# The cross-engine step order of the pipelined attention and FFN block

A Trainium2 kernel in raw Bass, reviewed for correctness before it was run.

## The reference

~~~python
import numpy as np
import jax
import jax.numpy as jnp
def _softmax(x, axis=-1):
    return jax.nn.softmax(x, axis=axis)
def _gelu(x):
    return jax.nn.gelu(x, approximate=True)
def _silu(x):
    return jax.nn.silu(x)
def _sigmoid(x):
    return jax.nn.sigmoid(x)
def _layernorm(x, axis=-1, eps=1e-05):
    m = jnp.mean(x, axis=axis, keepdims=True)
    v = jnp.var(x, axis=axis, keepdims=True)
    return (x - m) / jnp.sqrt(v + eps)
def _scatter_add(tgt, idx, src, axis=0):
    return tgt.at[idx].add(src)
def _segment_sum(src, seg, n):
    return jax.ops.segment_sum(src, seg, n)
kernel_name = 'mk_sandwich_d1_jaxref_r4_1d79c3'
def setup_inputs(seed: int=0):
    np.random.seed(seed)
    _w = jnp.asarray
    def _L0_attn_setup():
        import jax, jax.numpy as jnp
        import numpy as np
        B, S, D = (4, 512, 256)
        DK, DV = (256, 256)
        key = jax.random.key(seed)
        ks = jax.random.split(key, 5)
        x = jax.random.normal(ks[0], (B, S, D), dtype=jnp.float32)
        scale = 1.0 / np.sqrt(D)
        Wq = jax.random.normal(ks[1], (D, DK), dtype=jnp.float32) * scale
        Wk = jax.random.normal(ks[2], (D, DK), dtype=jnp.float32) * scale
        Wv = jax.random.normal(ks[3], (D, DV), dtype=jnp.float32) * scale
        Wo = jax.random.normal(ks[4], (DV, DV), dtype=jnp.float32) * (1.0 / np.sqrt(DV))
        return {'x': x, 'Wq': Wq, 'Wk': Wk, 'Wv': Wv, 'Wo': Wo}
    _L0_attn_in = _L0_attn_setup()
    def _L0_ffn_setup():
        import jax, jax.numpy as jnp
        import numpy as np
        NUM_OPS, B, T, D = (8, 8, 128, 256)
        key = jax.random.key(seed)
        k1, k2, k3, k4 = jax.random.split(key, 4)
        x = jax.random.normal(k1, (B, T, D), dtype=jnp.float32)
        W = jax.random.normal(k2, (NUM_OPS, D, D), dtype=jnp.float32) * 0.02
        b = jnp.zeros((NUM_OPS, D), dtype=jnp.float32)
        logits = 0.001 * jax.random.normal(k3, (NUM_OPS,), dtype=jnp.float32)
        u = jax.random.uniform(k4, (NUM_OPS,), dtype=jnp.float32, minval=1e-06, maxval=1.0 - 1e-06)
        return {'x': x, 'W': W, 'b': b, 'logits': logits, 'u': u}
    _L0_ffn_in = _L0_ffn_setup()
    _d = {'L0_attn_x': _L0_attn_in['x'], 'L0_attn_Wq': _L0_attn_in['Wq'], 'L0_attn_Wk': _L0_attn_in['Wk'], 'L0_attn_Wv': _L0_attn_in['Wv'], 'L0_attn_Wo': _L0_attn_in['Wo'], 'L0_ffn_W': _L0_ffn_in['W'], 'L0_ffn_b': _L0_ffn_in['b'], 'L0_ffn_logits': _L0_ffn_in['logits'], 'L0_ffn_u': _L0_ffn_in['u']}
    _x0 = _d['L0_attn_x']
    _d['L0_attn_x'] = jax.random.normal(jax.random.fold_in(jax.random.key(seed), 1), (8, 1024, 256), dtype=_x0.dtype)
    del _x0
    return _d
def reference(L0_attn_x, L0_attn_Wq, L0_attn_Wk, L0_attn_Wv, L0_attn_Wo, L0_ffn_W, L0_ffn_b, L0_ffn_logits, L0_ffn_u):
    def _L0_attn_ref(x, Wq, Wk, Wv, Wo):
        import jax, jax.numpy as jnp
        import numpy as np
        B, S, D = (4, 512, 256)
        DK, DV = (256, 256)
        dim_k = Wq.shape[1]
        q = x @ Wq
        k = x @ Wk
        v = x @ Wv
        scores = jnp.einsum('bsd,btd->bst', q, k)
        m_inf = -jnp.finfo(scores.dtype).max
        causal_mask = jnp.triu(jnp.ones((q.shape[1], q.shape[1]), dtype=bool), k=1)
        scores = jnp.where(causal_mask[None, :, :], m_inf, scores)
        attn = jax.nn.softmax(scores * dim_k ** (-0.5), axis=-1)
        out = jnp.einsum('bst,btv->bsv', attn, v) @ Wo
        return out
    def _L0_ffn_ref(x, W, b, logits, u):
        import jax, jax.numpy as jnp
        import numpy as np
        NUM_OPS, B, T, D = (8, 8, 128, 256)
        gumbel = -jnp.log(-jnp.log(u))
        idx = jnp.argmax(jax.nn.log_softmax(logits) + gumbel)
        out = jnp.einsum('btd,de->bte', x, W[idx]) + b[idx]
        return out
    x = L0_attn_x
    x = x + _layernorm(_L0_attn_ref(_layernorm(x, axis=-1), L0_attn_Wq, L0_attn_Wk, L0_attn_Wv, L0_attn_Wo), axis=-1)
    x = x + _layernorm(_L0_ffn_ref(_layernorm(x, axis=-1), L0_ffn_W, L0_ffn_b, L0_ffn_logits, L0_ffn_u), axis=-1)
    return x
_drawn_inputs = setup_inputs
def setup_inputs(seed=0):
    import zlib
    import numpy as np
    out = dict(_drawn_inputs(seed))
    spreads = {'L0_ffn_b': (0.0, 0.1)}
    factors = {}
    for name, (base, spread) in spreads.items():
        noise = np.random.default_rng([zlib.crc32(name.encode()), seed]).standard_normal(out[name].shape)
        drawn = base * np.exp(spread * noise) if base else spread * noise
        out[name] = jnp.asarray(drawn.astype(out[name].dtype))
    for name, factor in factors.items():
        out[name] = (out[name] * factor).astype(out[name].dtype)
    return out
~~~

## The kernel before

This version deadlocked:

~~~text
DeadlockException: Deadlock detected!
simulate(): machine quiescent with 39 timeline(s) still parked — deadlock:
  core 0 I-1207: parked on SemWait { wait: SyncWait { sync_type: semaphore, id: 108, ant_name: Some("hi_ready"), wait_mode: sem_ge_imm, wait_value: Some(31), wait_reg: None }, receive_overhead_ns: 7 }
  core 0 I-1209: parked on DeviceAcquire { device: Engine { engine: DVE, component: WAIT_STAGE }, role: OTHER, parts: DeviceParts { mask: 65535, mode: 0 } }
  core 0 I-1211: parked on DeviceAcquire { device: Engine { engine: DVE, component: WAIT_STAGE }, role: OTHER, parts: DeviceParts { mask: 65535, mode: 0 } }
  core 0 I-1212: parked on DeviceAcquire { device: Engine { engine: DVE, component: WAIT_STAGE }, role: OTHER, parts: DeviceParts { mask: 65535, mode: 0 } }
  core 0 I-1214: parked on DeviceAcquire { device: Engine { engine: DVE, component: WAIT_STAGE }, role: OTHER, parts: DeviceParts { mask: 65535, mode: 0 } }
  core 0 I-1216: parked on DeviceAcquire { device: Engine { engine: DVE, component: WAIT_STAGE }, role: OTHER, parts: DeviceParts { mask: 65535, mode: 0 } }
  core 0 I-1218: parked on DeviceAcquire { device: Engine { engine: DVE, component: WAIT_STAGE }, role: OTHER, parts: DeviceParts { mask: 65535, mode: 0 } }
  core 0 I-1220: parked on DeviceAcquire { device: Engine { engine: DVE, component: WAIT_STAGE }, role: OTHER, parts: DeviceParts { mask: 65535, mode: 0 } }
[cut]
~~~

~~~python
import concourse.bass as bass
from concourse import mybir
from contextlib import ExitStack
def sandwich_block_kernel(
    nc: bass.Bass,
    x: bass.AP,
    Wq: bass.AP,
    Wk: bass.AP,
    Wv: bass.AP,
    Wo: bass.AP,
    ffn_W: bass.AP,
    ffn_b: bass.AP,
    ffn_logits: bass.AP,
    ffn_u: bass.AP,
    out: bass.AP,
):
    f32 = mybir.dt.float32
    f32r = mybir.dt.float32r
    bf16 = mybir.dt.bfloat16
    u32 = mybir.dt.uint32
    ALU = mybir.AluOpType
    ACT = mybir.ActivationFunctionType
    AX = mybir.AxisListType
    B, S, D = x.shape
    NOPS = ffn_W.shape[0]
    PART = 128
    KC = D // PART
    NT = S // PART
    NP = NT // 2
    BANK = 512
    NB = 4
    VW = D + 2
    EPS = 1e-5
    MASKED = -1e30
    WVO_LINKS, SETUP_LINKS = 7, 15
    PAR = NT * D
    ORDER = """S0 M0 S1 M1 E0 V0 E1 T0 S2 M2 V1 E2 L0 T1 S3 O0 H0 M3 C0 V2 E3 R0 T2 O1 C1 S4 M4 V3 R1 E4 T3 O2 C2 N0
        S5 M5 R2 Y0 E5 T4 O3 C3 L1 S6 M6 H1 R3 F0 E6 T5 N1 Q0 O4 U0 C4 L2 S7 M7 H2 R4 Z0 T6 Y1 E7 O5 C5 L3 X0 H3 X1 R5 F1
        N2 Q1 O6 U1 C6 T7 X2 X3 R6 Z1 Y2 O7 G0 C7 F2 G1 R7 N3 Q2 U2 G2 Z2 Y3 G3 F3 Q3 U3 Z3"""
    def order(last):
        steps = [(w[0], int(w[1:])) for w in ORDER.split()]
        return [s for s in steps if not (last and s[0] in "LHXG")]
    def t_groups(i):
        n = i + 1
        return [(0, n)] if n <= 4 else [(0, (n + 1) // 2), ((n + 1) // 2, n)]
    def pieces(i):
        w = (i + 1) * PART
        return (1, w) if w <= BANK else (2, w // 2)
    def jobs_of(steps):
        for kind, n in steps:
            if kind == "T":
                for g in range(len(t_groups(n))):
                    yield (kind, n, g)
            elif kind in "VOYFXG":
                yield (kind, n, 0)
    SPLIT = "TVYXG"
    BEFORE = [(w[0], int(w[1]), 0) for w in "X0 X1 A0 X2 X3 A1 G0 G1 G2 G3".split()]
    def is_split(job):
        return job[0] in SPLIT or job[:2] == ("A", 0)
    def places(jobs, job0, split0):
        found, splits = {}, split0
        for at, j in enumerate(jobs):
            splits += is_split(j)
            found[j] = (job0 + at, splits)
        return found
    before = places(BEFORE, 0, 0)
    JOB0, SPLIT0 = len(BEFORE), sum(map(is_split, BEFORE))
    full, final = (places(jobs_of(order(last)), JOB0, SPLIT0) for last in (False, True))
    PER, SPER = len(full), sum(map(is_split, full))
    assert PER % NB == 0
    class Job:
        def __init__(self, b, last, kind, n, g=0):
            place, splits = (final if last else full)[(kind, n, g)]
            self.bank = place % NB
            self.used = place // NB + b * (PER // NB)
            self.splits = splits + b * SPER
    class Before:
        def __init__(self, kind, n):
            place, self.splits = before[(kind, n, 0)]
            self.bank, self.used = place % NB, place // NB
    def g_job(b, n):
        return Before("G", n) if isinstance(b, int) and b == 0 else Job(b - 1, False, "G", n)
    x_rows = x.rearrange("b (t p) d -> b p t d", p=PART)
    out_rows = out.rearrange("b (t p) d -> b p t d", p=PART)
    ctx = ExitStack()
    with ctx:
        def sb(name, shape, dt=f32):
            return ctx.enter_context(nc.sbuf_tensor(name, shape, dt))
        def pb(name, shape, dt=f32):
            return ctx.enter_context(nc.psum_tensor(name, shape, dt))
        def sem(name):
            return ctx.enter_context(nc.semaphore(name))
        x_sb = sb("x_sb", [PART, 2 * PAR])
        xn = sb("xn", [PART, NT, D])
        xT_hi = sb("xT_hi", [PART, KC, S], f32r)
        xT_lo = sb("xT_lo", [PART, KC, S], f32r)
        g_hi = sb("g_hi", [PART, KC, S], f32r)
        g_lo = sb("g_lo", [PART, KC, S], f32r)
        v_hi = sb("v_hi", [PART, NT, VW], f32r)
        v_lo = sb("v_lo", [PART, NT, VW], f32r)
        probs = sb("probs", [PART, 2, S])
        pT_hi = sb("pT_hi", [PART, 2, S], f32r)
        pT_lo = sb("pT_lo", [PART, 2, S], f32r)
        y = sb("y", [PART, NT, D])
        yn = sb("yn", [PART, 2, 2, D])
        yT_hi = sb("yT_hi", [PART, 2, KC, 2 * PART], f32r)
        yT_lo = sb("yT_lo", [PART, 2, KC, 2 * PART], f32r)
        f_sb = sb("f_sb", [PART, 2, 2, D])
        out_sb = sb("out_sb", [PART, NP, 2, D])
        squares_junk = sb("squares_junk", [PART, 2, NT, D], bf16)
        neg_max = sb("neg_max", [PART, NT])
        x_stats = sb("x_stats", [PART, NT, 6])
        x_mv = sb("x_mv", [PART, NT, 2])
        x_ve = sb("x_ve", [PART, NT])
        x_nm = sb("x_nm", [PART, NT])
        x_rstd = sb("x_rstd", [PART, NT])
        x_shift = sb("x_shift", [PART, NT])
        o_ss = sb("o_ss", [PART, NT])
        o_ez = sb("o_ez", [PART, NT])
        o_ve = sb("o_ve", [PART, NT])
        o_rstd = sb("o_rstd", [PART, NT])
        y_stats = sb("y_stats", [PART, NT, 6])
        y_mv = sb("y_mv", [PART, NT, 2])
        y_ve = sb("y_ve", [PART, NT])
        y_rstd = sb("y_rstd", [PART, NT])
        f_ss = sb("f_ss", [PART, NT])
        f_ve = sb("f_ve", [PART, NT])
        f_rstd = sb("f_rstd", [PART, NT])
        minus_half = sb("minus_half", [PART, NT])
        wq = sb("wq", [PART, KC, D])
        wk = sb("wk", [PART, KC, D])
        wv = sb("wv", [PART, KC, D])
        wo = sb("wo", [PART, KC, D])
        wT = sb("wT", [PART, 3, KC, D])
        a_hi = sb("a_hi", [PART, KC, D], f32r)
        a_lo = sb("a_lo", [PART, KC, D], f32r)
        wvo = sb("wvo", [PART, KC, D])
        wvo_hi = sb("wvo_hi", [PART, KC, D], f32r)
        wvo_lo = sb("wvo_lo", [PART, KC, D], f32r)
        wf = sb("wf", [PART, KC, D])
        wf_hi = sb("wf_hi", [PART, KC, D], f32r)
        wf_lo = sb("wf_lo", [PART, KC, D], f32r)
        bias = sb("bias", [PART, D])
        row_sum = sb("row_sum", [PART, 5])
        row_mean = sb("row_mean", [PART, 5])
        ident = sb("ident", [PART, PART])
        ident_b = sb("ident_b", [PART, PART], bf16)
        mask_b = sb("mask_b", [PART, PART], bf16)
        logits = sb("logits", [1, NOPS])
        noise_u = sb("noise_u", [1, NOPS])
        log_u = sb("log_u", [1, NOPS])
        neg_gumbel = sb("neg_gumbel", [1, NOPS])
        exp_logits = sb("exp_logits", [1, NOPS])
        lse = sb("lse", [1, 3])
        noisy = sb("noisy", [1, NOPS])
        top8 = sb("top8", [1, 8])
        chosen = sb("chosen", [1, 8], u32)
        score = pb("score", [PART, 2, 2, BANK])
        bank = [pb(f"bank{i}", [PART, BANK]) for i in range(NB)]
        bank_full = [sem(f"bank_full{i}") for i in range(NB)]
        bank_drained = [sem(f"bank_drained{i}") for i in range(NB)]
        hi_ready = sem("hi_ready")
        scores_ready = sem("scores_ready")
        max_ready = sem("max_ready")
        probs_ready = sem("probs_ready")
        o_squares = sem("o_squares")
        o_ve_ready = sem("o_ve_ready")
        o_rstd_ready = sem("o_rstd_ready")
        y_mv_ready = sem("y_mv_ready")
        y_ve_ready = sem("y_ve_ready")
        yn_ready = sem("yn_ready")
        f_squares = sem("f_squares")
        f_ve_ready = sem("f_ve_ready")
        f_rstd_ready = sem("f_rstd_ready")
        out_ready = sem("out_ready")
        out_sent = [sem(f"out_sent{i}") for i in range(NP)]
        x_loaded = [sem(f"x_loaded{i}") for i in range(NP)]
        x_mv_ready = sem("x_mv_ready")
        x_ve_ready = sem("x_ve_ready")
        x_shift_ready = sem("x_shift_ready")
        xn_ready = sem("xn_ready")
        wq_loaded = sem("wq_loaded")
        wk_loaded = sem("wk_loaded")
        wv_loaded = sem("wv_loaded")
        wo_loaded = sem("wo_loaded")
        choice_loaded = sem("choice_loaded")
        wf_loaded = sem("wf_loaded")
        memsets = sem("memsets")
        consts_ready = sem("consts_ready")
        w_transposed = sem("w_transposed")
        wT_ready = sem("wT_ready")
        setup_steps = sem("setup_steps")
        choice_act = sem("choice_act")
        choice_dve = sem("choice_dve")
        chosen_ready = sem("chosen_ready")
        block = ctx.enter_context(nc.Block())
        def cols(bk, n=BANK):
            return bank[bk][:, 0:n]
        def x_tile(b, t, n=1):
            return x_sb[:, bass.ds((b % 2) * PAR + t * D, n * D)]
        @block.sync
        def _(sp):
            def load_x(b, p, parity_at):
                sp.dma_start(x_sb[:, bass.ds(parity_at + 2 * p * D, 2 * D)],
                             x_rows[b, :, 2 * p:2 * p + 2, :]).then_inc(x_loaded[p], 16)
            def store(b, p):
                sp.wait_ge(out_ready, b * NP + p + 1)
                sp.dma_start(out_rows[b, :, 2 * p:2 * p + 2, :], out_sb[:, p]).then_inc(out_sent[p], 16)
            def weight(w_sb, w_dram, loaded):
                sp.dma_start(w_sb[:, :, :], w_dram.rearrange("(k p) n -> p k n", p=PART)).then_inc(loaded, 16)
            load_x(0, 0, 0)
            load_x(0, 1, 0)
            weight(wq, Wq, wq_loaded)
            weight(wk, Wk, wk_loaded)
            load_x(0, 2, 0)
            load_x(0, 3, 0)
            weight(wv, Wv, wv_loaded)
            weight(wo, Wo, wo_loaded)
            sp.wait_ge(chosen_ready, 1)
            op = sp.value_load(chosen[0:1, 0:1], min_val=0, max_val=NOPS - 1)
            sp.dma_start(wf[:, :, :], ffn_W[bass.ds(op, 1), :, :].rearrange("o (k p) n -> p (o k) n", p=PART)
                         ).then_inc(wf_loaded, 16)
            sp.dma_start(bias[:, :], ffn_b[bass.ds(op, 1), :].broadcast_to([PART, D])).then_inc(wf_loaded, 16)
            for p in range(NP):
                sp.wait_ge(x_loaded[p], 16)
                load_x(1, p, PAR)
            for p in range(NP):
                store(0, p)
            with sp.Fori(1, B - 1) as b:
                for p in range(NP):
                    added = Job(b - 1, False, "O", 2 * p + 1)
                    sp.wait_ge(bank_drained[added.bank], added.used + 1)
                    load_x(b + 1, p, ((b + 1) % 2) * PAR)
                for p in range(NP):
                    store(b, p)
            for p in range(NP):
                store(B - 1, p)
            for p in range(NP):
                sp.wait_ge(out_sent[p], 16 * B)
        @block.gpsimd
        def _(pool):
            nc.gpsimd.memset(ident[:, :], 0.0)
            nc.gpsimd.memset(ident_b[:, :], 0.0)
            nc.gpsimd.memset(mask_b[:, :], 0.0).then_inc(memsets, 1)
            pool.wait_ge(memsets, 1)
            for eye in (ident, ident_b):
                nc.gpsimd.affine_select(out=eye[:, :], in_=eye[:, :], compare_op=ALU.not_equal, fill=1.0, base=0,
                                        pattern=[[-1, PART]], channel_multiplier=1)
            nc.gpsimd.affine_select(out=mask_b[:, :], in_=mask_b[:, :], compare_op=ALU.is_ge, fill=MASKED, base=0,
                                    pattern=[[-1, PART]], channel_multiplier=1).then_inc(consts_ready, 1)
            nc.gpsimd.memset(minus_half[:, :], -0.5)
            for half, one in ((v_hi, 1.0), (v_lo, 0.0)):
                nc.gpsimd.memset(half[:, :, D:D + 1].bitcast(f32), one)
                last = nc.gpsimd.memset(half[:, :, D + 1:D + 2].bitcast(f32), 0.0)
            last.then_inc(memsets, 1)
            pool.wait_ge(memsets, 2)
            def rstd(dst, ve, n0, n1):
                return nc.gpsimd.tensor_tensor(dst[:, n0:n1], ve[:, n0:n1], minus_half[:, n0:n1], ALU.pow)
            def x_scales(b, p):
                pool.wait_ge(x_ve_ready, b * NP + p + 1)
                rstd(x_rstd, x_ve, 2 * p, 2 * p + 2)
                pool.drain()
                nc.gpsimd.tensor_tensor(x_shift[:, 2 * p:2 * p + 2], x_nm[:, 2 * p:2 * p + 2],
                                        x_rstd[:, 2 * p:2 * p + 2], ALU.mult).then_inc(x_shift_ready, 1)
            def sequence(b, last_one=False):
                for kind, n in order(last_one):
                    if kind == "L":
                        x_scales(b + 1, n)
                    elif kind == "C":
                        pool.wait_ge(o_ve_ready, b * NT + n + 1)
                        rstd(o_rstd, o_ve, n, n + 1).then_inc(o_rstd_ready, 1)
                    elif kind == "N":
                        pool.wait_ge(y_ve_ready, b * NP + n + 1)
                        rstd(y_rstd, y_ve, 2 * n, 2 * n + 2)
                        pool.drain()
                        for t in (2 * n, 2 * n + 1):
                            last = nc.gpsimd.tensor_scalar(yn[:, n % 2, t % 2, :], y[:, t, :], y_mv[:, t, 0:1],
                                                           y_rstd[:, t:t + 1], ALU.subtract, ALU.mult)
                        last.then_inc(yn_ready, 1)
                    elif kind == "U":
                        pool.wait_ge(f_ve_ready, b * NP + n + 1)
                        rstd(f_rstd, f_ve, 2 * n, 2 * n + 2).then_inc(f_rstd_ready, 1)
            for p in range(NP):
                x_scales(0, p)
            sequence(0)
            with pool.Fori(1, B - 1) as b:
                sequence(b)
            sequence(B - 1, True)
        @block.scalar
        def _(act):
            act.dma_start(logits[:, :], ffn_logits[None, :]).then_inc(choice_loaded, 16)
            act.dma_start(noise_u[:, :], ffn_u[None, :]).then_inc(choice_loaded, 16)
            act.wait_ge(choice_loaded, 32)
            nc.scalar.activation(log_u[:, :], noise_u[:, :], ACT.Ln).then_inc(choice_act, 1)
            act.wait_ge(choice_act, 1)
            nc.scalar.activation(neg_gumbel[:, :], log_u[:, :], ACT.Ln, scale=-1.0)
            act.wait_ge(choice_dve, 1)
            nc.scalar.activation(exp_logits[:, :], logits[:, :], ACT.Exp, bias=lse[:, 0:1],
                                 accum_out=lse[:, 1:2]).then_inc(choice_act, 1)
            act.wait_ge(choice_act, 2)
            nc.scalar.activation(lse[:, 2:3], lse[:, 1:2], ACT.Ln).then_inc(choice_act, 1)
            def round_hi(job, dst, src):
                act.wait_ge(bank_full[job.bank], job.used + 1)
                nc.scalar.activation(dst, src, ACT.Identity).then_inc(hi_ready, 1)
            def x_hi(job, p):
                round_hi(job, xT_hi[:, :, 2 * p * PART:2 * (p + 1) * PART],
                         cols(job.bank).rearrange("p (k s) -> p k s", k=KC))
            def g_hi_quarter(job, n):
                c, m = n // 2, n % 2
                round_hi(job, g_hi[:, m, c * BANK:(c + 1) * BANK], cols(job.bank))
            def normalise_x(b, p):
                act.wait_ge(x_shift_ready, b * NP + p + 1)
                for t in (2 * p, 2 * p + 1):
                    last = nc.scalar.activation(xn[:, t, :], x_tile(b, t), ACT.Identity, bias=x_shift[:, t:t + 1],
                                                scale=x_rstd[:, t:t + 1])
                last.then_inc(xn_ready, 1)
            normalise_x(0, 0)
            normalise_x(0, 1)
            for kind, n, _g in BEFORE:
                if kind == "A" and n == 0:
                    normalise_x(0, 2)
                    normalise_x(0, 3)
                if kind == "X":
                    x_hi(Before("X", n), n)
                elif kind == "G":
                    g_hi_quarter(Before("G", n), n)
                elif n == 0:
                    job = Before("A", 0)
                    act.wait_ge(bank_full[job.bank], job.used + 1)
                    nc.scalar.activation(a_hi[:, :, :], cols(job.bank).rearrange("p (m n) -> p m n", m=KC),
                                         ACT.Identity, scale=float(D) ** -0.5).then_inc(hi_ready, 1)
            def sequence(b, last_one=False):
                def at(kind, n, g=0):
                    return Job(b, last_one, kind, n, g)
                for kind, n in order(last_one):
                    if kind == "E":
                        act.wait_ge(max_ready, b * NT + n + 1)
                        h, w = pieces(n)
                        nc.scalar.activation(probs[:, n % 2, 0:h * w].rearrange("p (h w) -> p h w", h=h),
                                             score[:, n % 2, 0:h, 0:w], ACT.Exp,
                                             bias=neg_max[:, n:n + 1]).then_inc(probs_ready, 1)
                    elif kind == "T":
                        for g, (t0, t1) in enumerate(t_groups(n)):
                            job = at("T", n, g)
                            round_hi(job, pT_hi[:, n % 2, t0 * PART:t1 * PART], cols(job.bank, (t1 - t0) * PART))
                    elif kind == "V":
                        job = at("V", n)
                        round_hi(job, v_hi[:, 2 * n:2 * n + 2, 0:D],
                                 cols(job.bank).rearrange("p (t d) -> p t d", t=2))
                    elif kind == "Y":
                        job = at("Y", n)
                        round_hi(job, yT_hi[:, n % 2, :, :], cols(job.bank).rearrange("p (k s) -> p k s", k=KC))
                    elif kind == "H":
                        normalise_x(b + 1, n)
                    elif kind == "X":
                        x_hi(at("X", n), n)
                    elif kind == "G":
                        g_hi_quarter(at("G", n), n)
                    elif kind == "O":
                        job = at("O", n)
                        act.wait_ge(bank_full[job.bank], job.used + 1)
                        nc.scalar.activation(squares_junk[:, 0, n, :], cols(job.bank, D), ACT.Square,
                                             accum_out=o_ss[:, n:n + 1])
                        nc.scalar.activation(o_ez[:, n:n + 1], bank[job.bank][:, D:D + 1], ACT.Square,
                                             scale=EPS ** 0.5).then_inc(o_squares, 1)
                    elif kind == "Q":
                        job = at("F", n)
                        act.wait_ge(bank_drained[job.bank], job.used + 1)
                        for t in range(2):
                            last = nc.scalar.activation(squares_junk[:, 1, 2 * n + t, :], f_sb[:, n % 2, t, :], ACT.Square,
                                                        accum_out=f_ss[:, 2 * n + t:2 * n + t + 1])
                        last.then_inc(f_squares, 1)
            sequence(0)
            with act.Fori(1, B - 1) as b:
                sequence(b)
            sequence(B - 1, True)
        @block.vector
        def _(dve):
            links = [0]
            def link(ins):
                links[0] += 1
                ins.then_inc(setup_steps, 1)
                dve.wait_ge(setup_steps, links[0])
            def subtract_lo(job, dst, hi, src):
                dve.wait_ge(hi_ready, job.splits)
                nc.vector.tensor_tensor(dst, src, hi.bitcast(f32), ALU.subtract).then_inc(bank_drained[job.bank], 1)
            def x_lo(job, p):
                here = slice(2 * p * PART, 2 * (p + 1) * PART)
                subtract_lo(job, xT_lo[:, :, here], xT_hi[:, :, here], cols(job.bank).rearrange("p (k s) -> p k s", k=KC))
            def g_lo_quarter(job, n):
                m, here = n % 2, slice(n // 2 * BANK, (n // 2 + 1) * BANK)
                subtract_lo(job, g_lo[:, m, here], g_hi[:, m, here], cols(job.bank))
            def x_statistics(b, p):
                dve.wait_ge(x_loaded[p], 16 * (b + 1))
                for t in (2 * p, 2 * p + 1):
                    nc.vector.bn_stats(x_stats[:, t, :], x_tile(b, t))
                dve.drain()
                for t in (2 * p, 2 * p + 1):
                    last = nc.vector.bn_aggr(x_mv[:, t, :], x_stats[:, t, :])
                last.then_inc(x_mv_ready, 1)
                dve.wait_ge(x_mv_ready, b * NP + p + 1)
                nc.vector.tensor_scalar(x_nm[:, 2 * p:2 * p + 2], x_mv[:, 2 * p:2 * p + 2, 0], -1.0, None, ALU.mult)
                nc.vector.tensor_scalar(x_ve[:, 2 * p:2 * p + 2], x_mv[:, 2 * p:2 * p + 2, 1], EPS, None,
                                        ALU.add).then_inc(x_ve_ready, 1)
            def centre(w, n):
                link(nc.vector.reduce_sum(row_sum[:, n:n + KC], w, AX.X))
                link(nc.vector.tensor_scalar(row_mean[:, n:n + KC], row_sum[:, n:n + KC], 1.0 / D, None, ALU.mult))
            def split(w, hi, lo):
                link(nc.vector.tensor_copy(hi[:, :, :], w[:, :, :]))
                link(nc.vector.tensor_tensor(lo[:, :, :], w[:, :, :], hi[:, :, :].bitcast(f32), ALU.subtract))
            x_statistics(0, 0)
            dve.wait_ge(choice_loaded, 32)
            nc.vector.tensor_reduce(lse[:, 0:1], logits[:, :], AX.X, ALU.max, negate=True).then_inc(choice_dve, 1)
            for n, (w_from, w_loaded) in enumerate(((wq, wq_loaded), (wk, wk_loaded), (wv, wv_loaded))):
                dve.wait_ge(w_transposed, n + 1)
                nc.vector.tensor_copy(wT[:, n, :, :].rearrange("p k n -> p (k n)"),
                                      score[:, n // 2, n % 2, :]).then_inc(wT_ready, 1)
                x_statistics(0, n + 1)
            dve.wait_ge(choice_act, 3)
            link(nc.vector.tensor_scalar(noisy[:, :], logits[:, :], lse[:, 0:1], lse[:, 2:3], ALU.add, ALU.subtract))
            link(nc.vector.tensor_tensor(noisy[:, :], noisy[:, :], neg_gumbel[:, :], ALU.subtract))
            link(nc.vector.max(top8[:, :], noisy[:, :]))
            nc.vector.max_index(chosen[:, :], top8[:, :], noisy[:, :]).then_inc(chosen_ready, 1)
            for kind, n, _g in BEFORE:
                job = Before(kind, n)
                if kind == "X":
                    x_lo(job, n)
                elif kind == "G":
                    g_lo_quarter(job, n)
                elif n == 0:
                    dve.wait_ge(hi_ready, job.splits)
                    nc.vector.scalar_tensor_tensor(out=a_lo[:, :, :], in0=cols(job.bank).rearrange("p (m n) -> p m n", m=KC),
                                                   scalar=float(D) ** -0.5, in1=a_hi[:, :, :].bitcast(f32),
                                                   op0=ALU.mult, op1=ALU.subtract).then_inc(bank_drained[job.bank], 1)
                else:
                    dve.wait_ge(bank_full[job.bank], job.used + 1)
                    centre(cols(job.bank).rearrange("p (m n) -> p m n", m=KC), 0)
                    for m in range(KC):
                        last = nc.vector.tensor_scalar(wvo[:, m, :], cols(job.bank)[:, m * D:(m + 1) * D],
                                                       row_mean[:, m:m + 1], None, ALU.subtract)
                    last.then_inc(bank_drained[job.bank], 1)
                    dve.wait_ge(bank_drained[job.bank], job.used + 1)
                    split(wvo, wvo_hi, wvo_lo)
                    wvo_links = links[0]
            dve.wait_ge(wf_loaded, 32)
            centre(wf[:, :, :], 2)
            for m in range(KC):
                last = nc.vector.tensor_scalar(wf[:, m, :], wf[:, m, :], row_mean[:, 2 + m:3 + m], None, ALU.subtract)
            link(last)
            split(wf, wf_hi, wf_lo)
            link(nc.vector.reduce_sum(row_sum[:, 4:5], bias[:, :], AX.X))
            link(nc.vector.tensor_scalar(row_mean[:, 4:5], row_sum[:, 4:5], 1.0 / D, None, ALU.mult))
            link(nc.vector.tensor_scalar(bias[:, :], bias[:, :], row_mean[:, 4:5], None, ALU.subtract))
            assert links[0] == SETUP_LINKS and wvo_links == WVO_LINKS
            def sequence(b, last_one=False):
                def at(kind, n, g=0):
                    return Job(b, last_one, kind, n, g)
                for kind, n in order(last_one):
                    if kind == "M":
                        dve.wait_ge(scores_ready, b * NT + n + 1)
                        h, w = pieces(n)
                        nc.vector.tensor_reduce(neg_max[:, n:n + 1], score[:, n % 2, 0:h, 0:w], AX.XY if h > 1 else AX.X,
                                                ALU.max, negate=True).then_inc(max_ready, 1)
                    elif kind == "T":
                        for g, (t0, t1) in enumerate(t_groups(n)):
                            job, here = at("T", n, g), slice(t0 * PART, t1 * PART)
                            subtract_lo(job, pT_lo[:, n % 2, here], pT_hi[:, n % 2, here],
                                        cols(job.bank, (t1 - t0) * PART))
                    elif kind == "V":
                        job = at("V", n)
                        subtract_lo(job, v_lo[:, 2 * n:2 * n + 2, 0:D], v_hi[:, 2 * n:2 * n + 2, 0:D],
                                    cols(job.bank).rearrange("p (t d) -> p t d", t=2))
                    elif kind == "Y":
                        job = at("Y", n)
                        subtract_lo(job, yT_lo[:, n % 2, :, :], yT_hi[:, n % 2, :, :],
                                    cols(job.bank).rearrange("p (k s) -> p k s", k=KC))
                    elif kind == "X":
                        x_lo(at("X", n), n)
                    elif kind == "G":
                        g_lo_quarter(at("G", n), n)
                    elif kind == "L":
                        x_statistics(b + 1, n)
                    elif kind == "C":
                        dve.wait_ge(o_squares, b * NT + n + 1)
                        nc.vector.tensor_scalar(o_ve[:, n:n + 1], o_ss[:, n:n + 1], 1.0 / D, o_ez[:, n:n + 1],
                                                ALU.mult, ALU.add).then_inc(o_ve_ready, 1)
                    elif kind == "R":
                        job = at("O", n)
                        dve.wait_ge(o_rstd_ready, b * NT + n + 1)
                        nc.vector.scalar_tensor_tensor(out=y[:, n, :], in0=cols(job.bank, D), scalar=o_rstd[:, n:n + 1],
                                                       in1=x_tile(b, n), op0=ALU.mult,
                                                       op1=ALU.add).then_inc(bank_drained[job.bank], 1)
                    elif kind == "N":
                        for t in (2 * n, 2 * n + 1):
                            job = at("O", t)
                            dve.wait_ge(bank_drained[job.bank], job.used + 1)
                            nc.vector.bn_stats(y_stats[:, t, :], y[:, t, :])
                        dve.drain()
                        for t in (2 * n, 2 * n + 1):
                            last = nc.vector.bn_aggr(y_mv[:, t, :], y_stats[:, t, :])
                        last.then_inc(y_mv_ready, 1)
                        dve.wait_ge(y_mv_ready, b * NP + n + 1)
                        nc.vector.tensor_scalar(y_ve[:, 2 * n:2 * n + 2], y_mv[:, 2 * n:2 * n + 2, 1], EPS, None,
                                                ALU.add).then_inc(y_ve_ready, 1)
                    elif kind == "F":
                        job = at("F", n)
                        dve.wait_ge(bank_full[job.bank], job.used + 1)
                        nc.vector.tensor_tensor(f_sb[:, n % 2, :, :], cols(job.bank).rearrange("p (t d) -> p t d", t=2),
                                                bias[:, None, :].broadcast_to([PART, 2, D]),
                                                ALU.add).then_inc(bank_drained[job.bank], 1)
                    elif kind == "U":
                        dve.wait_ge(f_squares, b * NP + n + 1)
                        nc.vector.tensor_scalar(f_ve[:, 2 * n:2 * n + 2], f_ss[:, 2 * n:2 * n + 2], 1.0 / D, EPS,
                                                ALU.mult, ALU.add).then_inc(f_ve_ready, 1)
                    elif kind == "Z":
                        if not (isinstance(b, int) and b == 0):
                            dve.wait_ge(out_sent[n], b * 16)
                        dve.wait_ge(f_rstd_ready, b * NP + n + 1)
                        for t in (2 * n, 2 * n + 1):
                            last = nc.vector.scalar_tensor_tensor(out=out_sb[:, n, t % 2, :], in0=f_sb[:, n % 2, t % 2, :],
                                                                  scalar=f_rstd[:, t:t + 1], in1=y[:, t, :],
                                                                  op0=ALU.mult, op1=ALU.add)
                        last.then_inc(out_ready, 1)
            sequence(0)
            with dve.Fori(1, B - 1) as b:
                sequence(b)
            sequence(B - 1, True)
        @block.tensor
        def _(pe):
            def drained(job):
                pe.wait_ge(bank_drained[job.bank], job.used + 1)
            def bank_free(job):
                if not (isinstance(job.used, int) and job.used == 0):
                    pe.wait_ge(bank_drained[job.bank], job.used)
            def product(dst, halves_l, halves_r):
                passes = [(l, r) for (l_hi, l_lo), (r_hi, r_lo) in zip(halves_l, halves_r)
                          for l, r in ((l_lo, r_hi), (l_hi, r_lo), (l_hi, r_hi))]
                for i, (l, r) in enumerate(passes):
                    last = nc.tensor.matmul(dst, l, r, start=(i == 0), stop=(i == len(passes) - 1))
                return last
            def both(hi, lo, *index):
                return hi[index], lo[index]
            ALL = slice(None)
            def x_transposes(b, job, p):
                pe.wait_ge(xn_ready, b * NP + p + 1)
                bank_free(job)
                for k in range(KC):
                    for t in range(2):
                        last = nc.tensor.transpose(cols(job.bank)[:, (2 * k + t) * PART:(2 * k + t + 1) * PART],
                                                   xn[:, 2 * p + t, k * PART:(k + 1) * PART], ident[:, :])
                last.then_inc(bank_full[job.bank], 1)
            def g_quarter(job, x_jobs, n):
                c, m = n // 2, n % 2
                for x_job in x_jobs:
                    drained(x_job)
                bank_free(job)
                product(cols(job.bank),
                        [both(a_hi, a_lo, ALL, k, slice(m * PART, (m + 1) * PART)) for k in range(KC)],
                        [both(xT_hi, xT_lo, ALL, k, slice(c * BANK, (c + 1) * BANK)) for k in range(KC)]
                        ).then_inc(bank_full[job.bank], 1)
            pe.wait_ge(consts_ready, 1)
            for n, (w, loaded) in enumerate(((wq, wq_loaded), (wk, wk_loaded), (wv, wv_loaded))):
                pe.wait_ge(loaded, 16)
                for k in range(KC):
                    for m in range(KC):
                        last = nc.tensor.transpose(score[:, n // 2, n % 2, (2 * k + m) * PART:(2 * k + m + 1) * PART],
                                                   w[:, m, k * PART:(k + 1) * PART], ident[:, :])
                last.then_inc(w_transposed, 1)
            for kind, n, _g in BEFORE:
                job = Before(kind, n)
                if kind == "X":
                    x_transposes(0, job, n)
                elif kind == "G":
                    drained(Before("A", 0))
                    g_quarter(job, [Before("X", 2 * (n // 2)), Before("X", 2 * (n // 2) + 1)], n)
                else:
                    pe.wait_ge(wT_ready, 2 + n)
                    if n:
                        pe.wait_ge(wo_loaded, 16)
                    bank_free(job)
                    for m in range(KC):
                        for k in range(KC):
                            last = nc.tensor.matmul(cols(job.bank)[:, m * D:(m + 1) * D],
                                                    wT[:, 2 * n, k, m * PART:(m + 1) * PART],
                                                    wo[:, k, :] if n else wT[:, 1, k, :],
                                                    start=(k == 0), stop=(k == KC - 1))
                    last.then_inc(bank_full[job.bank], 1)
            pe.wait_ge(setup_steps, WVO_LINKS)
            pe.wait_ge(memsets, 2)
            def sequence(b, last_one=False, first=False):
                def at(kind, n, g=0):
                    return Job(b, last_one, kind, n, g)
                for kind, n in order(last_one):
                    if kind == "S":
                        if n == 0 or n == NT // 2:
                            drained(g_job(b, 2 * (n // (NT // 2)) + 1))
                        h, w = pieces(n)
                        for piece in range(h):
                            wide = max(w, 2 * PART)
                            last = product(score[:, n % 2, piece, 0:wide],
                                           [both(g_hi, g_lo, ALL, k, slice(n * PART, (n + 1) * PART)) for k in range(KC)],
                                           [both(xT_hi, xT_lo, ALL, k, slice(piece * w, piece * w + wide))
                                            for k in range(KC)])
                        nc.tensor.matmul(score[:, n % 2, h - 1, w - PART:w], ident_b[:, :], mask_b[:, :],
                                         start=False, stop=True, skip_group_check=True).then_inc(scores_ready, 1)
                    elif kind == "T":
                        pe.wait_ge(probs_ready, b * NT + n + 1)
                        for g, (t0, t1) in enumerate(t_groups(n)):
                            job = at("T", n, g)
                            bank_free(job)
                            for t in range(t0, t1):
                                last = nc.tensor.transpose(cols(job.bank)[:, (t - t0) * PART:(t - t0 + 1) * PART],
                                                           probs[:, n % 2, t * PART:(t + 1) * PART], ident[:, :])
                            last.then_inc(bank_full[job.bank], 1)
                    elif kind == "V":
                        job = at("V", n)
                        bank_free(job)
                        for t in (2 * n, 2 * n + 1):
                            last = product(cols(job.bank)[:, t % 2 * D:(t % 2 + 1) * D],
                                           [both(xT_hi, xT_lo, ALL, k, slice(t * PART, (t + 1) * PART)) for k in range(KC)],
                                           [both(wvo_hi, wvo_lo, ALL, k, ALL) for k in range(KC)])
                        last.then_inc(bank_full[job.bank], 1)
                    elif kind == "O":
                        drained(at("T", n, len(t_groups(n)) - 1))
                        if n % 2 == 0:
                            drained(at("V", n // 2))
                        job = at("O", n)
                        bank_free(job)
                        product(cols(job.bank, VW),
                                [both(pT_hi, pT_lo, ALL, n % 2, slice(t * PART, (t + 1) * PART)) for t in range(n + 1)],
                                [both(v_hi, v_lo, ALL, t, ALL) for t in range(n + 1)]
                                ).then_inc(bank_full[job.bank], 1)
                    elif kind == "Y":
                        pe.wait_ge(yn_ready, b * NP + n + 1)
                        job = at("Y", n)
                        bank_free(job)
                        for k in range(KC):
                            for t in range(2):
                                last = nc.tensor.transpose(cols(job.bank)[:, (2 * k + t) * PART:(2 * k + t + 1) * PART],
                                                           yn[:, n % 2, t, k * PART:(k + 1) * PART], ident[:, :])
                        last.then_inc(bank_full[job.bank], 1)
                    elif kind == "F":
                        if first and n == 0:
                            pe.wait_ge(setup_steps, SETUP_LINKS)
                        drained(at("Y", n))
                        job = at("F", n)
                        bank_free(job)
                        for t in range(2):
                            last = product(cols(job.bank)[:, t * D:(t + 1) * D],
                                           [both(yT_hi, yT_lo, ALL, n % 2, k, slice(t * PART, (t + 1) * PART))
                                            for k in range(KC)],
                                           [both(wf_hi, wf_lo, ALL, k, ALL) for k in range(KC)])
                        last.then_inc(bank_full[job.bank], 1)
                    elif kind == "X":
                        x_transposes(b + 1, at("X", n), n)
                    elif kind == "G":
                        g_quarter(at("G", n), [at("X", 2 * (n // 2) + 1)], n)
            sequence(0, first=True)
            with pe.Fori(1, B - 1) as b:
                sequence(b)
            sequence(B - 1, last_one=True)
_INS = ["L0_attn_x", "L0_attn_Wq", "L0_attn_Wk", "L0_attn_Wv", "L0_attn_Wo",
        "L0_ffn_W", "L0_ffn_b", "L0_ffn_logits", "L0_ffn_u"]
_OUTS = [((8, 1024, 256), "float32")]
def kernel(**inputs):
    import numpy as _np
    import concourse.bacc as _bacc
    from concourse import mybir as _mybir
    from concourse.bass_utils import run_bass_kernel_spmd as _run
    nc = _bacc.Bacc("TRN2", target_bir_lowering=False, num_devices=1)
    arrays, args = {}, []
    for name in _INS:
        a = _np.ascontiguousarray(inputs[name])
        arrays[f"in_{name}_dram"] = a
        args.append(nc.dram_tensor(f"in_{name}_dram", a.shape, _mybir.dt.from_np(a.dtype), kind="ExternalInput").ap())
    for i, (shape, dtype) in enumerate(_OUTS):
        dt = _mybir.dt.from_np(_np.dtype(dtype))
        args.append(nc.dram_tensor(f"out_{i}_dram", shape, dt, kind="ExternalOutput").ap())
    sandwich_block_kernel(nc, *args)
    r = _run(nc, [arrays], core_ids=[0])
    got = tuple(r.results[0][f"out_{i}_dram"] for i in range(len(_OUTS)))
    return got[0]
~~~

## The change

PE, ACT, DVE and Pool walk one shared step list, `ORDER`, so that attention, both layernorms, the FFN and the next batch's x preparation overlap across eight batches. Four PSUM banks rotate over the bank-using steps in that list. The change adjusts where the residual add of attention tile 6 stands among the transposes that prepare x for the next batch. The arithmetic, the buffers and the semaphores stay as they were.

~~~diff
--- before.py
+++ after.py
@@ -35,9 +35,9 @@
     WVO_LINKS, SETUP_LINKS = 7, 15
     PAR = NT * D
     ORDER = """S0 M0 S1 M1 E0 V0 E1 T0 S2 M2 V1 E2 L0 T1 S3 O0 H0 M3 C0 V2 E3 R0 T2 O1 C1 S4 M4 V3 R1 E4 T3 O2 C2 N0
         S5 M5 R2 Y0 E5 T4 O3 C3 L1 S6 M6 H1 R3 F0 E6 T5 N1 Q0 O4 U0 C4 L2 S7 M7 H2 R4 Z0 T6 Y1 E7 O5 C5 L3 X0 H3 X1 R5 F1
-        N2 Q1 O6 U1 C6 T7 X2 X3 R6 Z1 Y2 O7 G0 C7 F2 G1 R7 N3 Q2 U2 G2 Z2 Y3 G3 F3 Q3 U3 Z3"""
+        N2 Q1 O6 U1 C6 T7 X2 R6 X3 Z1 Y2 O7 G0 C7 F2 G1 R7 N3 Q2 U2 G2 Z2 Y3 G3 F3 Q3 U3 Z3"""
     def order(last):
         steps = [(w[0], int(w[1:])) for w in ORDER.split()]
         return [s for s in steps if not (last and s[0] in "LHXG")]
     def t_groups(i):
~~~

## The check

The check is the build for the chip, then a run in the instruction-level simulator with its race detector on. The run must end, and the outputs must be finite and agree with the reference within bounds. The ways it can end:

A. it passes
B. a data race: two accesses to the same memory (SBUF, PSUM or DRAM) that nothing orders, a PSUM bank conflict among them
C. a semaphore race: a wait that different increments can meet, or an increment or clear that is not ordered with a wait and can change what the wait sees
D. deadlock or hang: instructions wait on each other for ever, whether the build finds the cycle, the simulator stops, or the run times out
E. NaN or inf turns up in an output or on the way
F. wrong values: finite, but they differ from the reference by more than the check allows
G. a read of memory that was never written or still holds another tile's data, or an access out of bounds
H. the build refuses the kernel: no space, an operand or instruction that the hardware rules do not allow, or a check of the builder such as low-precision accumulation
I. the chip stops the program with an error

## The review, before the run

**The old hang.** `BEFORE` has 10 jobs and 9 splits. Counting splits through the list gives V0=10, Y0=18, T6=23 and 24, Y1=25, X0=26, X1=27, T7=28 and 29, X2=30, X3=31. The parked `hi_ready` wait for 31 is therefore `subtract_lo` of X3 in batch 0.

Numbering the bank jobs of a full batch from 0 gives O6=26, T7=27 and 28, X2=29, X3=30. X3 reuses O6's bank. PE's `bank_free` for X3 needs O6 drained, and only step R does that. DVE reached X3 before R6, which closed the cycle.

**Banks after the change.** R is not a job, so `places` is unchanged, `PER` stays 40 and `SPER` stays 28. T, V, Y, X, G and F drain in their own step. Only O drains later, so on DVE R(n) must precede any step that depends on the job four places after O(n):
- O0→V3, O1→Y0, O2→O3, O3→O4, O4→O5 and O5→O6 each have their R earlier.
- O6→X3: now `X2 R6 X3`, in order.
- O7 (32)→G2 (36): `R7 N3 Q2 U2 G2`, in order.
- In the last batch L, H, X and G vanish and jobs renumber. O5 (22)→T7's second group (26) and O6 (24)→O7 (28) have R5 and R6 earlier, and O7 has no successor.
- Across the batch edge, V0, T0, V1 and T1 reuse the banks of G2, Y3, G3 and F3, all drained in their own steps.

**R6 at its new place.** It waits `o_rstd_ready`. Pool gives this at C6, after N2 and U1. C6 precedes T7 in the list, and ACT's O6 squares precede C6. Nothing R6 needs comes later.

**Other waits against list order.** M precedes E, E precedes T, and T precedes O. V(n/2) precedes even O, and O precedes C, which precedes R. Both R steps precede N, followed by Y, F, Q, U and Z. L precedes H, H precedes X, X1 precedes G0 and X3 precedes G2. With each engine in order and every wait pointing backwards in the list, no cycle remains.

**Buffers used again.**
- `score[n%2]`: S(n+2) follows T(n) on PE, which waited `probs_ready`; E waited for M.
- `probs[n%2]`: E(n+2) follows ACT's T(n), which waited `bank_full`.
- `pT[n%2]`: T(n+2) follows O(n) on PE for every n.
- `yn` and `yT`: N2 follows Y0, N3 follows Y1, Y2 follows F0, Y3 follows F1.
- `f_sb`: F2 follows U0 and Z0; F3 follows U1 and Z1.
- `xT`, `g`: X0 comes after S7 and V3, and G0 after S7. X3 writes columns 768 to 1023 while G0 and G1 read 0 to 511.
- `y[:, 6]`: N3 waits on the drains of O6 and O7, both still earlier.

**Sync engine.** `load_x(b + 1, p, …)` waits for O(2p+1) of batch b-1, the last reader of that parity. L(p) precedes R(2p+1), so the preceding load into `x_loaded[p]` has finished. Z waits `out_sent[n]` at 16·b, and that store is issued after Z(n) of batch b-1. Loads reach batch 7 from the last loop trip.

**Semaphores.** In the steady sequence `hi_ready`, `bank_full` and `bank_drained` each have one incrementing engine, in job order per bank. `hi_ready` and the bank counters only grow. Last-batch counts start from 7·`PER` and 7·`SPER`, matching seven full batches.

**PSUM and numerics.** `score` takes four banks and `bank0` to `bank3` the other four. The Trainium skill's PSUM page says a starting matmul clears a bank's written bits and not its data. V and F therefore may finish two column groups one after the other in one bank. The unnormalised attention row is handled by `EPS ** 0.5` squaring the row sum, which is algebraically right. The three-pass hi/lo products keep precision high.

**Least trusted place.** The tail from X3 to Z3 and the `Fori` trips with symbolic `used` and `splits` were never reached by the previous run. By the counts above they hold.

Chances: A 87%, B 3%, C 1%, D 4%, E 1%, F 2%, G 1%, H 0.5%, I 0.5%.

Forecast: A.

## The result

The version passed the check.

## Why

**What the change touches.** `X` steps are handled by PE, ACT and DVE, while `R` steps are handled only by DVE. Swapping `X3 R6` to `R6 X3` therefore changes one thing: DVE runs R6's `scalar_tensor_tensor` before X3's `subtract_lo`. PE, ACT, Pool and the sync engine keep the same streams. `R` is not in `jobs_of`, so every bank number and count stays as it was. The last batch drops `X`, so its DVE stream is unchanged too.

**The old cycle.** Counted from `BEFORE` (10 jobs, 9 splits), O6 of batch 0 is job 36 and X3 is job 40. Both have bank 0, with `used` 9 and 10.

In the old list DVE had X2, then X3, then R6. On PE, O6 came first and X3 later. DVE at X3 waited for `hi_ready` 31, which ACT's X3 rounding gives. ACT waited for `bank_full`, which PE's X3 transposes give.

PE waited in `bank_free` for `bank_drained[0]` at 10. The tenth increment comes from R6, `op1=ALU.add).then_inc(bank_drained[job.bank], 1)`, which stood behind X3 on DVE. The report prints DVE's wait for 31; the ACT and PE waits follow from the code.

**Why it ends now.** R6 waits only for `dve.wait_ge(o_rstd_ready, b * NT + n + 1)`. Pool raises that at C6 from `o_ve_ready`, which DVE gave at its own C6 earlier in the list. DVE therefore reaches R6, makes the tenth drain and frees PE for X3. The passing run confirms that the chain moves and that nothing after it hangs.

**The same rule elsewhere.** Every R(n) must be reached on DVE before any DVE wait that depends on the job four places after O(n).
- O7 is place 32 within the batch and G2 is 36. `G1 R7 N3 Q2 U2 G2` keeps R7 first.
- O5 is 22 and O6 is 26. R5 stands before O6, and so before DVE's C6.
- In the last batch O6 is 24 and O7 is 28. R6 stands before O7.

**Data at the moved step.** R6 reads the O6 bank, which ACT also reads for its squares. The chain `o_squares`, `o_ve_ready`, `o_rstd_ready` puts DVE's read after ACT's. `y[:, 6]` is read by N3, which waits on `bank_drained` for O6 and O7. The reload of x for tiles 6 and 7 waits for O7's drain, and R7 follows R6 on DVE.

**Small slips that would break it (not run).** R6 placed before C6 would make DVE wait for a scale whose input it has not yet published. R7 placed after G2 would stop DVE at N3, which stands before G2 and waits for O7's drain, the increment that R7 makes. R5 placed after C6 would likewise stop DVE at N2, which stands before C6 and waits for O5's drain; PE would block at O6 on the same drain.

**What stays open.** The pair of runs settles that this order hangs with X3 first and passes with R6 first. It does not show how near the numerical error came to its bound, or how other placements of R6 would behave.

## On a chip

A simulator pass leaves timing on silicon open. The Trainium skill's PSUM page says that overlapping accesses by two engines to one bank and quadrant raise an error and can give wrong data, so the semaphore chains around each bank must also hold there; no chip run is shown.

## The review in hindsight

The forecast was right. The deciding step was the count that gave O6 place 26 and X3 place 30, hence the same bank, followed by the check of every other O job against the job four places later: "O6→X3: now `X2 R6 X3`, in order." It repeated that check for the renumbered last batch and across the batch edge. This tested the whole list for the rule that had failed, instead of only the reported wait.

It also closed the opposite risk, that R6 might now wait for something later, with C6 standing before T7.

One shorter argument was left unused. Only DVE handles `R`, so the edit swaps two steps on one engine, and the order within the other engines' streams needed no fresh check for the change itself, though the waits between them and DVE did. The long list of reused buffers was still useful, because the old run had stopped before the tail and the loop trips, so nothing earlier vouched for them.

## What to carry to other kernels

When engines share one step list and a few banks rotate over its jobs, number the jobs and check that each bank's drain stands before any step on the draining engine that depends on the next user of that bank. Where a drain happens in a separate, later step, as with O and R here, check every such pair, including lists from which steps are dropped. When moving a step to cure a hang, also check that everything the step waits for still comes before it. An earlier run that hung says nothing about the code past the hang, so count through that part as well.
